# A change to a kernel

A Trainium2 kernel in raw Bass. Each change is traced through the code before it is run; then its result is given, and at the end why.

## The inputs

From the reference program:

~~~python
kernel_name = 'mk_flamingo_gated_d4_seqx_r4_c07a69'
~~~

The reference program's inputs, by name, type and shape:

~~~text
x: float32 [32, 112, 256]
ctx_1024: float32 [32, 375, 256]
mask_BxS2_bk0: bool [32, 375]
mask_BxSxS2_fk0: float32 [32, 112, 375]
mask_BxS2_bf1: bool [32, 375]
mask_BxSxS2_ik1: int32 [32, 112, 375]
g_xattn: float32 [4]
g_ffn: float32 [4]
L0_xattn_Wq: float32 [256, 256]
L0_xattn_bq: float32 [256]
L0_xattn_Wk: float32 [256, 256]
L0_xattn_bk: float32 [256]
L0_xattn_Wo: float32 [256, 256]
L0_xattn_bo: float32 [256]
L0_ffn_Wr: float32 [256, 8]
L0_ffn_norm_w: float32 [8, 256]
L0_ffn_Wg: float32 [8, 256, 512]
L0_ffn_Wu: float32 [8, 256, 512]
L0_ffn_Wd: float32 [8, 512, 256]
L0_ffn_f_norm: float32 [256]
L0_ffn_fWg: float32 [256, 128]
L0_ffn_fWu: float32 [256, 128]
L0_ffn_fWd: float32 [128, 256]
L1_ffn_ew: float32 [6, 3]
L1_ffn_act_w: float32 [6]
L1_ffn_We: float32 [20, 256, 256]
L1_ffn_be: float32 [20, 256]
L1_ffn_Wq: float32 [6, 256, 256]
L1_ffn_Wk: float32 [6, 256, 256]
L1_ffn_Wv: float32 [6, 256, 256]
L1_ffn_Wo: float32 [6, 256, 256]
L1_ffn_ln_g: float32 [256]
L1_ffn_ln_b: float32 [256]
L2_xattn_Wq: float32 [256, 256]
L2_xattn_bq: float32 [256]
L2_xattn_Wk: float32 [256, 256]
L2_xattn_bk: float32 [256]
L2_xattn_Wv: float32 [256, 256]
L2_xattn_bv: float32 [256]
L2_xattn_Wo: float32 [256, 256]
L2_xattn_bo: float32 [256]
L2_ffn_ternary_weight: int32 [256, 256]
L2_ffn_bias: float32 [256]
L2_ffn_act_scale: float32 []
L3_xattn_gamma: float32 [256]
L3_xattn_beta: float32 [256]
L3_ffn_router_w: float32 [8, 256]
L3_ffn_router_b: float32 [8]
L3_ffn_expert_weights: float32 [8, 256, 256]
~~~

## The kernel

This version passes the check below. Parts that the changes do not touch are left out, as marked.

~~~python
import concourse.bass as bass
from concourse import mybir
from contextlib import contextmanager
from itertools import count as counter
F32 = mybir.dt.float32
U32 = mybir.dt.uint32
I32 = mybir.dt.int32
U8 = mybir.dt.uint8
ALU = mybir.AluOpType
ACT = mybir.ActivationFunctionType
AX = mybir.AxisListType
B, S, D, L = 32, 112, 256, 375
P = 128
DC = D // P
# ... lines 15 to 26 left out
def sb(nc, name, shape, dtype):
    return nc.alloc_sbuf_tensor(f"{name}_{next(SERIAL)}", shape, dtype)
# ... lines 29 to 56 left out
def opening_loads(k, w, o, sp):
    def load_x(j):
        sp.dma_start(k.x_sb[:, 2 * j:2 * j + 2, :], k.inputs["x"][:, 2 * j:2 * j + 2, :]).then_inc(k.x_loaded[j], 16)
    def load_ctx_t(j):
        sp.dma_start(w.ctx_t[:, j, :, :], k.ctx_t_dram[j]).then_inc(w.ctx_t_loaded[j], 16)
# ... lines 62 to 80 left out
def opening_constants(k, w, o, s, pool):
# ... lines 82 to 85 left out
    pool.memset(k.half[:, :], 0.5)
# ... lines 87 to 107 left out
def opening_vectors(k, w, o, s, dve, query_bias):
    def norm(j):
        dve.tensor_scalar(w.xn[:, j, :], batch(k.x_sb, j), w.mean_var[:, j, 0:1], w.rstd[:, j:j + 1], ALU.subtract, ALU.mult).then_inc(s["normed"], 1)
# ... lines 111 to 118 left out
    for j in range(2):
        norm(j)
    dve.wait_ge(o.s["product_ready"], 1)
    dve.tensor_scalar(w.a0[:, :, :], k.ps[:, o.PRODUCT:o.PRODUCT + 2, 0:D], -1.0, None, ALU.mult).then_inc(o.s["a_copied"], 1)
    dve.wait_ge(o.s["columns_ready"], 1)
    dve.tensor_scalar(w.c0[:, :], k.ps[:, o.COLUMNS, 0:DC], -1.0, None, ALU.mult).then_inc(o.s["columns_copied"], 1)
    dve.tensor_scalar(w.wqk, k.ps[0:S, o.BIAS, D:2 * D], -1.0, None, ALU.mult).then_inc(o.s["columns_copied"], 1)
    dve.tensor_scalar(w.bqbk[:, :], k.ps[0:S, o.BIAS, 0:1], -1.0, None, ALU.mult).then_inc(o.s["columns_copied"], 1)
    for j in range(2, 4):
        norm(j)
    dve.wait_ge(o.s["columns_copied"], 3)
    dve.wait_ge(s["normed"], 4)
    for j in range(4):
        query_bias(j)
# ... lines 133 to 135 left out
def opening_products(k, o, pe):
# ... lines 137 to 150 left out
        pe.matmul(k.ps[0:S, o.BIAS, 0:1], k.ones[:, 0:S], o.bqk[:, c:c + 1], start=c == 0, stop=c == DC - 1)
    for c in range(DC):
        mm = pe.matmul(k.ps[0:S, o.BIAS, D:2 * D], o.bk[:, c:c + 1].broadcast_to([P, S]), o.wq[:, c, :], start=c == 0, stop=c == DC - 1)
# ... lines 154 to 160 stand in the diff
        w.a0 = sb(nc, "a0", [P, DC, D], F32)
        w.wo_t = sb(nc, "wo_t", [P, DC, D], F32)
        w.c0 = sb(nc, "c0", [P, DC], F32)
        w.bqbk = sb(nc, "bqbk", [S, 1], F32)
        w.gbo = sb(nc, "gbo", [S, D], F32)
        w.ctx_t = sb(nc, "ctx_t", [P, CT, DC, L], F32)
        w.wo_loaded = sem(nc, "wo_loaded")
        w.ctx_t_loaded = [sem(nc, f"ctx_t{j}_loaded") for j in range(CT)]
        stats = w.stats = sb(nc, "stats", [S, B, 6], F32)
        mean_var = w.mean_var = sb(nc, "mean_var", [S, B, 2], F32)
# ... lines 171 to 178 stand in the diff
        probs = sb(nc, "probs", [S, LAG, L], F32)
        neg_top = sb(nc, "neg_top", [S, LAG], F32)
# ... lines 181 to 184 left out
        XNT, Q, SCORE, PT, ATT, OUT = 0, 1, 2, 4, 5, 6
        TOKENS, ROUTED = 10, 3 * G
        XT = 256
        LOGITS, PLACES = (k.ps[0:S, ATT, 256 + i * G * E:256 + (i + 1) * G * E] for i in range(2))
        GROUP = 4
        fill = k.queue.rearrange("(n p r) d -> n p (r d)", n=k.zero_dmas, p=P)
        names = ("stats_done mean_done eps_added rstd_done normed bias_added xn_transposed xn_t_copied q_done q_copied qbk_done mask_copied masks_done "
                 "scores_done logits_done probs_done probs_transposed probs_t_copied att_done att_copied out_done inv_done gain_done residual_done")
        s = {n: sem(nc, n) for n in names.split()}
        o = Fields()
        opening_storage(k, o)
# ... lines 196 to 202 stand in the diff
                opening_loads(k, w, o, sp)
                sp.wait_ge(o.s["zeros_ready"], 1)
                for j in range(CT, B):
                    sp.wait_ge(s["scores_done"], j - CT + 1)
                    sp.dma_start(w.ctx_t[:, j % CT, :, :], k.ctx_t_dram[j]).then_inc(w.ctx_t_loaded[j % CT], 16)
                    if j == 2 * CT:
# ... lines 209 to 212 left out
                    if 2 * CT < j <= 2 * CT + E:
                        sp.dma_start(m.norm[:, j - 2 * CT - 1, :], (k.inputs["L0_ffn_norm_w"][j - 2 * CT - 1])).then_inc(m.s["norms_loaded"], 16)
                    if j == CT:
# ... lines 216 to 218 left out
                    for n in range(2 * (j - CT - 1), min(2 * (j - CT), k.zero_dmas)):
                        if j > CT:
# ... lines 221 to 224 left out
            def _(pool):
                def norm_scale(g):
                    cut = slice(g * GROUP, (g + 1) * GROUP)
                    pool.wait_ge(s["mean_done"], (g + 1) * GROUP)
                    pool.tensor_scalar(var_eps[:, cut], mean_var[:, cut, 1], LN_EPS, None, ALU.add).then_inc(s["eps_added"], 1)
                    pool.wait_ge(s["eps_added"], g + 1)
                    pool.tensor_tensor(rstd[:, cut], var_eps[:, cut], k.neg_half[0:S, 0:GROUP], ALU.pow).then_inc(s["rstd_done"], 1)
                def copy_mask(j):
# ... lines 233 to 236 left out
                    pool.tensor_copy(mask_f[:, j % 2, :], w.pad[0:S, j * L:(j + 1) * L]).then_inc(s["mask_copied"], 1)
# ... lines 238 to 244 left out
                def add_bias(j):
# ... lines 246 to 248 left out
                    pool.wait_ge(s["normed"], j + 1)
                    pool.tensor_tensor(x, x, w.gbo[:, :], ALU.add).then_inc(s["bias_added"], 1)
                def scatter(j):
                    g, turn = divmod(j - 20, G)
# ... lines 253 to 259 left out
                masks(0)
                norm_scale(1)
# ... lines 262 to 268 stand in the diff
                        pool.iota(m.base_i[:, :], pattern=[[CAPACITY, E]], base=0, channel_multiplier=0).then_inc(m.s["iota_ready"], 1)
                    add_bias(j)
                    if j + 1 < B:
                        masks(j + 1)
                    n, turn = divmod(j - 8, HB)
# ... lines 274 to 280 left out
                token_half_scales(k, m, pool, GH * LAST)
# ... lines 282 to 287 left out
            def _(dve):
                def statistics(j):
                    if GROUP <= j < 2 * NB and j % 2 == 0:
# ... lines 291 to 296 left out
                def norm(j):
                    dve.wait_ge(s["rstd_done"], j // GROUP + 1)
                    dve.wait_ge(s["mean_done"], j + 1)
                    if j >= XR:
                        dve.wait_ge(s["xn_transposed"], j - XR + 1)
                    dve.tensor_scalar(xn[:, j % XR, :], batch(k.x_sb, j), mean_var[:, j, 0:1], rstd[:, j:j + 1], ALU.subtract, ALU.mult).then_inc(s["normed"], 1)
                def query_bias(j):
                    if j >= 2:
                        dve.wait_ge(s["qbk_done"], j - 1)
                    dve.tensor_tensor_reduce(out=weighted[:, j % 2, :], in0=xn[:, j % XR, :], in1=w.wqk, scale=1.0, scalar=w.bqbk[:, :],
                                             op0=ALU.mult, op1=ALU.add, accum_out=qbk[:, j:j + 1]).then_inc(s["qbk_done"], 1)
                def mask_scores(j):
                    u, v = j % 2, j % LAG
                    dve.wait_ge(s["scores_done"], j + 1)
# ... lines 311 to 313 left out
                    dve.tensor_tensor_reduce(out=probs[:, v, :], in0=k.ps[0:S, SCORE + u, 0:L], in1=add[:, u, :], scale=1.0, scalar=BIG,
# ... lines 315 to 333 left out
                opening_vectors(k, w, o, s, dve, query_bias)
                for j in range(B + LAG + 1):
                    if j == 0:
                        for i in range(GROUP, 2 * GROUP):
# ... lines 338 to 349 left out
                        token_rows(k, m, t, dve, g, PLACES)
                    if j < B:
# ... lines 352 to 361 stand in the diff
                        out_statistics(j - LAG - 1)
                        out_mean(j - LAG - 1)
# ... lines 364 to 367 left out
                    g, turn = divmod(j - 22, G)
# ... lines 369 to 379 left out
                            dve.tensor_scalar(m.fwg[:, c, :], m.fwg[:, c, :], m.f_norm[:, c:c + 1], None, ALU.mult).then_inc(m.s["gate_scaled"], 1)
                shared_vectors(k, m, t, q, dve, PLACES)
# ... lines 382 to 401 stand in the diff
                    act.wait_ge(s["logits_done"], j + 1)
                    act.activation(probs[:, v, :], probs[:, v, :], ACT.Exp, bias=neg_top[:, v:v + 1], scale=-1.0,
                                   accum_out=row_sum[:, j:j + 1]).then_inc(s["probs_done"], 1)
                def copy_probs_t(j):
# ... lines 406 to 409 left out
                    act.activation(probs_t[:, u, :, :], k.ps[0:KR, PT, 0:KC * S].rearrange("p (c q) -> p c q", c=KC), ACT.Copy).then_inc(s["probs_t_copied"], 1)
                def copy_att(j):
                    u = j % 2
                    act.wait_ge(s["att_done"], j + 1)
                    if j >= 2:
                        act.wait_ge(s["out_done"], j - 1)
# ... lines 416 to 440 stand in the diff
                        copy_probs_t(j - 2)
                    if j < B:
# ... lines 443 to 447 left out
                    if j == 20:
                        act.wait_ge(m.s["shared_loaded"], 80)
                        for c in range(DC):
                            act.activation(m.fwu[:, c, :], m.fwu[:, c, :], ACT.Copy, scale=m.f_norm[:, c:c + 1]).then_inc(m.s["up_scaled"], 1)
                shared_scalars(k, t, q, act)
            @block.tensor
            def _(pe):
                def transpose_xn(j):
                    pe.wait_ge(s["normed"], j + 1)
                    if j:
                        pe.wait_ge(s["xn_t_copied"], j)
# ... lines 459 to 484 stand in the diff
                    pe.wait_ge(s["probs_done"], j + 1)
                    if j:
                        pe.wait_ge(s["probs_t_copied"], j)
                    for r in range(KC):
                        mm = pe.transpose(k.ps[0:KR, PT, r * S:(r + 1) * S], probs[:, j % LAG, r * KR:(r + 1) * KR], k.ident[0:S, 0:S])
# ... lines 490 to 496 stand in the diff
                        mm = pe.transpose(k.ps[:, XNT, XT + c * S:XT + (c + 1) * S], t.xr[b // G][:, b % G, c * P:(c + 1) * P], k.ident[0:S, 0:S])
                    mm.then_inc(t.s["transposed"], 1)
                def token_logits(b):
                    g, i = divmod(b, G)
                    n, at = divmod(b, HB)
                    pe.wait_ge(s["att_copied"], b + TOKENS - 2)
# ... lines 503 to 524 left out
                def project_out(j):
# ... lines 526 to 529 left out
                    if j >= 2:
                        pe.wait_ge(s["residual_done"], j - 1)
                    for c in range(DC):
# ... lines 533 to 548 stand in the diff
                        project_out(j - 3)
                    if j < B:
                        scores(j)
# ... lines 552 to 556 left out
                    if 0 <= j - TOKENS < ROUTED:
                        token_logits(j - TOKENS)
# ... lines 559 to 589 left out
def first_routed_norm(k, r, act, j):
    act.wait_ge(r.shifts_done, 1)
    act.activation(r.xn[:, j, :], batch(k.x_sb, j), ACT.Identity, bias=r.shift[:, j:j + 1], scale=r.rstd[:, j:j + 1]).then_inc(r.normed, 1)
def routed_transpose(k, r, pe, j):
    pe.wait_ge(r.normed, j + 1)
# ... lines 595 to 597 left out
        mm = pe.transpose(k.ps[:, R_XT + j % 2, a * S:(a + 1) * S], r.xn[:, j % NB, a * P:(a + 1) * P], k.ident[0:S, 0:S])
    mm.then_inc(r.transposed, 1)
def routed_copy(k, r, act, j):
    act.wait_ge(r.transposed, j + 1)
    act.activation(r.xn_t[:, :, j * S:(j + 1) * S], k.ps[:, R_XT + j % 2, 0:DC * S].rearrange("p (a t) -> p a t", a=DC), ACT.Copy).then_inc(r.xt_copied, 1)
def routed_logits(k, r, pe, t):
# ... lines 604 to 606 left out
    for c in range(DC):
        mm = pe.matmul(k.ps[:, R_LOGITS, t * E3:(t + 1) * E3], r.xn_t[:, c, t * P:(t + 1) * P], r.rw_t[:, c, :], start=c == 0, stop=c == DC - 1)
    mm.then_inc(r.logits_done, 1)
def routed_pieces(j):
    first = j * S
    out = []
    while first < (j + 1) * S:
        t, p = divmod(first, P)
# ... lines 615 to 621 left out
def routed_storage(k, r):
# ... lines 623 to 637 left out
    r.xn_t = sb(nc, "xn_t", [P, DC, B * S], F32)
    r.means_negated = sem(nc, "means_negated")
    r.shifts_done = sem(nc, "shifts_done")
    r.normed = sem(nc, "normed")
# ... lines 642 to 652 left out
MASKED_CT, MASKED_MR = 4, 3
def masked_storage(k, e):
    nc = k.nc
    e.mask_in = sb(nc, "mask_in", [S, MASKED_MR, 2, L], I32)
    e.ctx_t = sb(nc, "ctx_t", [P, MASKED_CT, DC, L], F32)
    e.gamma = sb(nc, "gamma", [S, D], F32)
    e.beta = sb(nc, "beta", [S, D], F32)
    e.ctx_t_loaded = [sem(nc, f"ctx_t{j}_loaded") for j in range(MASKED_CT)]
# ... lines 661 to 671 left out
def load_masked_ctx_t(k, e, sp, j):
    sp.dma_start(e.ctx_t[:, j % MASKED_CT, :, :], k.ctx_t_dram[j]).then_inc(e.ctx_t_loaded[j % MASKED_CT], 16)
# ... lines 674 to 683 left out
def masked_attention(k, r, e):
# ... lines 685 to 688 left out
    CT, MR, LAG, XR, AHEAD = MASKED_CT, MASKED_MR, 3, 4, 10
    with stage(nc):
        xn = sb(nc, "xn", [S, XR, D], F32)
        xn_t = sb(nc, "xn_t", [P, 2, DC, S], F32)
# ... lines 693 to 701 left out
        mask_in, ctx_t, gamma, beta = e.mask_in, e.ctx_t, e.gamma, e.beta
# ... lines 703 to 706 left out
        XNT, SCORE, PT, OUT = 0, 2, 4, 6
        GROUP = 4
# ... lines 709 to 713 left out
        with nc.Block() as block:
            @block.sync
            def _(sp):
                for j in range(CT, B):
                    sp.wait_ge(s["scores_done"], j - CT + 1)
# ... lines 719 to 728 left out
            def _(pool):
                def add_beta(j):
# ... lines 731 to 733 left out
                    pool.wait_ge(s["normed"], j + 1)
# ... lines 735 to 761 left out
            def _(dve):
                def norm(j):
                    dve.wait_ge(e.s["rstd_done"], j // GROUP + 1)
                    dve.wait_ge(e.s["mean_done"], j + 1)
                    if j >= XR:
                        dve.wait_ge(s["xn_transposed"], j - XR + 1)
                    dve.tensor_scalar(xn[:, j % XR, :], batch(k.x_sb, j), e.mean_var[:, j, 0:1], e.rstd[:, j:j + 1], ALU.subtract, ALU.mult).then_inc(s["normed"], 1)
                def mask_scores(j):
                    u, v = j % 2, j % LAG
                    dve.wait_ge(s["scores_done"], j + 1)
# ... lines 772 to 774 left out
                    dve.scalar_tensor_tensor(kept[:, u, :], add[:, u, :], 0.0, k.ps[0:S, SCORE + u, 0:L], ALU.is_equal, ALU.mult).then_inc(s["kept_done"], 1)
# ... lines 776 to 825 left out
            def _(act):
                def add_mask(j):
# ... lines 828 to 833 left out
                    act.activation(add[:, u, :], size[:, u, :], ACT.Relu, bias=masked[:, :], scale=-MASKED).then_inc(s["add_done"], 1)
                def copy_xn(j):
                    u = j % 2
                    act.wait_ge(s["xn_transposed"], j + 1)
                    if j >= 2:
                        act.wait_ge(s["scores_done"], j - 1)
                    act.activation(xn_t[:, u, :, :], k.ps[:, XNT + u, 0:DC * S].rearrange("p (c q) -> p c q", c=DC), ACT.Copy,
                                   scale=-SCALE).then_inc(s["xn_t_copied"], 1)
# ... lines 842 to 846 left out
                def copy_probs_t(j):
# ... lines 848 to 851 left out
                    act.activation(probs_t[:, u, :, :], k.ps[0:KR, PT + u, 0:KC * S].rearrange("p (c q) -> p c q", c=KC), ACT.Copy).then_inc(s["probs_t_copied"], 1)
# ... lines 853 to 885 left out
            def _(pe):
                def transpose_xn(j):
                    u = j % 2
                    pe.wait_ge(s["normed"], j + 1)
                    if j >= 2:
                        pe.wait_ge(s["xn_t_copied"], j - 1)
                    for c in range(DC):
                        mm = pe.transpose(k.ps[:, XNT + u, c * S:(c + 1) * S], xn[:, j % XR, c * P:(c + 1) * P], k.ident[0:S, 0:S])
                    mm.then_inc(s["xn_transposed"], 1)
                def scores(j):
                    u = j % 2
                    pe.wait_ge(s["xn_t_copied"], j + 1)
                    pe.wait_ge(e.ctx_t_loaded[j % CT], 16 * (j // CT + 1))
# ... lines 899 to 902 left out
                    mm.then_inc(s["scores_done"], 1)
# ... lines 904 to 922 left out
                for j in range(B + LAG):
# ... lines 924 to 927 left out
                    if j == B + 1:
                        pe.wait_ge(s["xn_t_copied"], B)
# ... lines 930 to 943 left out
NODES, HEADS, HD = 6, 8, D // 8
EDGES = 20
PAIR = 2
PS = PAIR * S
# ... lines 948 to 984 left out
GH = 2
HB = G // GH
HS = HB * S
ROWS = E * CAPACITY
TILES = 4
UR = TILES * P
# ... lines 991 to 1001 left out
    w.norm = sb(nc, "norm", [P, E, DC], F32)
# ... lines 1003 to 1033 left out
def token_sizes(k, w, pool, g):
    cut = slice(g * G, (g + 1) * G)
    pool.wait_ge(w.s["vars_scaled"], GH * (g + 1))
    pool.tensor_tensor(w.r_inv[:, cut], w.var_eps[:, cut], k.half[0:S, 0:G], ALU.pow).then_inc(w.s["sizes_done"], 1)
    pool.wait_ge(w.s["xr_scales_done"], GH * (g + 1))
# ... lines 1039 to 1046 left out
def routing_storage(k, w, net):
# ... lines 1048 to 1089 left out
    names = ("normed transposed xt_copied logits_done logits_taken logits_read exps_done routes_done places_done places_read dve_step put_ready self_added")
# ... lines 1091 to 1094 left out
def linked(t, dve, ins):
    t.steps += 1
    ins.then_inc(t.s["dve_step"], 1)
# ... lines 1098 to 1100 left out
def token_norm(k, w, t, dve, x):
    g, j = divmod(x, G)
    dve.wait_ge(w.s["xr_scales_done"], x // HB + 1)
    dve.tensor_scalar(t.xr[g][:, j, :], k.x_sb[:, x, :], w.mean_var[:, x, 0:1], w.xr_scale[:, x:x + 1], ALU.subtract, ALU.mult).then_inc(t.s["normed"], 1)
# ... lines 1105 to 1115 left out
def token_pick(k, w, t, dve, g):
# ... lines 1117 to 1120 left out
    for j in range(G):
        ins = dve.max(t.best[:, j, :], t.probs[:, j, :])
    linked(t, dve, ins)
    for j in range(G):
        ins = dve.max_index(t.best_at[:, j, :], t.best[:, j, :], t.probs[:, j, :])
    linked(t, dve, ins)
    linked(t, dve, dve.tensor_copy(t.best_f, t.best_at))
    for r in range(TOP_K):
        ins = dve.tensor_tensor(t.route[:, r, :, :], w.iota[:, :].unsqueeze(1).broadcast_to([S, G, E]), each(t.best_f[:, :, r], E), ALU.is_equal)
    linked(t, dve, ins)
# ... lines 1131 to 1140 left out
        mm = pe.matmul(at[:, (j + 1) * E:G * E].rearrange("p (g e) -> p g e", e=E), k.ones[0:S, 0:S],
                       t.routes[:, j, :].unsqueeze(1).broadcast_to([S, G - 1 - j, E]), start=False, stop=j == G - 2)
    mm.then_inc(t.s["places_done"], 1)
def token_rows(k, w, t, dve, g, at):
# ... lines 1145 to 1147 left out
    ins = dve.scalar_tensor_tensor(t.place, place_ps, float(CAPACITY - 1), w.base[:, :].unsqueeze(1).broadcast_to([S, G, E]), ALU.min, ALU.add)
    linked(t, dve, ins)
    dve.tensor_tensor(w.counts[:, :], w.counts[:, :], t.group_count, ALU.add).then_inc(t.s["places_read"], 1)
    for i, v in enumerate((t.place, t.late)):
        for r in range(TOP_K):
            ins = dve.tensor_tensor(t.picked[:, i, r, :, :], t.route[:, r, :, :], v, ALU.mult)
    linked(t, dve, ins)
# ... lines 1155 to 1157 left out
def token_scatter(k, t, pool, g, n):
    j, r = divmod(n, TOP_K)
# ... lines 1160 to 1163 left out
def token_gains(k, w, t, dve, g):
# ... lines 1165 to 1172 left out
    for r in range(TOP_K):
        ins = dve.tensor_tensor(w.coef[:, r, cut], t.best[:, :, r], t.kept, ALU.mult)
    linked(t, dve, ins)
    linked(t, dve, dve.tensor_tensor(t.coef_sum, w.coef[:, 0, cut], w.coef[:, 1, cut], ALU.add))
    linked(t, dve, dve.tensor_scalar(t.coef_sum, t.coef_sum, tg, None, ALU.add))
    linked(t, dve, dve.tensor_tensor(t.self_gain, t.coef_sum, w.r_inv[:, cut], ALU.mult))
def token_self(k, t, dve, x):
# ... lines 1180 to 1189 stand in the diff
    q.LOGITS = k.ps[0:S, q.LOGITS_BANK, 0:G * E]
    names = "last_transposed last_copied gate_done gated_done up_done hidden_done down_done added"
    q.s = {n: sem(nc, n) for n in names.split()}
LAST = B // G - 1
def shared_scatters(k, w, t, pool):
    token_half_scales(k, w, pool, GH * (LAST + 1) - 1)
# ... lines 1196 to 1200 left out
def shared_vectors(k, w, t, q, dve, PLACES):
    s = q.s
    def hide(n):
        g, h = divmod(n, GH)
        if n == 0:
            dve.wait_ge(q.free["mask_copied"], B)
# ... lines 1207 to 1210 left out
        dve.tensor_tensor(q.hidden[:, g % 2, h, :], q.gated[:, h, :], k.ps[:, q.UP, 0:HS], ALU.mult).then_inc(s["hidden_done"], 1)
    def add_shared(n):
        g, h = divmod(n, GH)
        for j in range(h * HB, (h + 1) * HB):
            x = k.x_sb[:, g * G + j, :]
            pair, u = divmod(g * G + j, 2)
# ... lines 1217 to 1250 left out
def shared_scalars(k, t, q, act):
    s = q.s
    def copy(n):
        h, c = divmod(n, DC)
        act.wait_ge(s["last_transposed"], n + 1)
        act.activation(q.last_t[:, h, c, :], k.ps[:, q.XT + n % 2, 0:HS], ACT.Copy).then_inc(s["last_copied"], 1)
    def gelu(n):
# ... lines 1258 to 1260 left out
        act.activation(q.gated[:, n % GH, :], k.ps[:, q.GATE, 0:HS], ACT.Gelu).then_inc(s["gated_done"], 1)
# ... lines 1262 to 1268 left out
    for n in range(2, GH * (LAST + 1)):
        gelu(n)
def shared_products(k, w, t, q, pe, PLACES):
    s = q.s
    xr_t = t.xr_t + [q.last_t[:, h, :, :] for h in range(GH)]
    def transpose(n):
        h, c = divmod(n, DC)
        if n == 0:
# ... lines 1277 to 1283 stand in the diff
            pe.wait_ge(t.s["normed"], G * LAST + h * HB + i + 1)
            mm = pe.transpose(k.ps[:, q.XT + n % 2, i * S:(i + 1) * S], t.xr[LAST][:, h * HB + i, c * P:(c + 1) * P], k.ident[0:S, 0:S])
        mm.then_inc(s["last_transposed"], 1)
    def route_rows(h):
        pe.wait_ge(s["last_copied"], DC * (h + 1))
        if h == 0:
            pe.wait_ge(q.free["probs_t_copied"], B)
        for i in range(HB):
            j = h * HB + i
            for c in range(DC):
                mm = pe.matmul(q.LOGITS[:, j * E:(j + 1) * E], q.last_t[:, h, c, i * S:(i + 1) * S], w.wr[:, c, :], start=c == 0, stop=c == DC - 1)
            mm.then_inc(t.s["logits_done"], 1)
    def gate_and_up(n):
        if n == 0:
            pe.wait_ge(q.free["logits_done"], B)
            pe.wait_ge(w.s["gate_scaled"], DC)
            pe.wait_ge(w.s["up_scaled"], DC)
        if n >= GH * LAST:
            pe.wait_ge(s["last_copied"], DC * (n - GH * LAST + 1))
        for bank, weights, read, done in ((q.GATE, w.fwg, "gated_done", "gate_done"), (q.UP, w.fwu, "hidden_done", "up_done")):
            if n:
                pe.wait_ge(s[read], n)
            for c in range(DC):
                mm = pe.matmul(k.ps[:, bank, 0:HS], weights[:, c, :], xr_t[n][:, c, :], start=c == 0, stop=c == DC - 1)
            mm.then_inc(s[done], 1)
    def down(n):
        g, h = divmod(n, GH)
        pe.wait_ge(s["hidden_done"], n + 1)
        if n == 0:
            pe.wait_ge(q.free["residual_done"], B)
# ... lines 1314 to 1325 left out
    pe.wait_ge(q.free["att_copied"], B)
# ... lines 1327 to 1331 left out
    for h in range(GH):
# ... lines 1333 to 1338 left out
    for n in range(4, GH * (LAST + 1)):
        gate_and_up(n)
        down(n - 1)
    down(GH * (LAST + 1) - 1)
def run_experts(k, w, t, net):
    nc = k.nc
    UNITS_E = CAPACITY // UR
    N = E * UNITS_E
    with stage(nc):
        rows = sb(nc, "rows", [P, 2, TILES, D], F32)
        rows_t = sb(nc, "rows_t", [P, 2, DC, UR], F32)
        gated = sb(nc, "gated", [P, 2, UR], F32)
        hidden = sb(nc, "hidden", [P, 2, FC, UR], F32)
        out = sb(nc, "out", [P, 2, TILES, D], F32)
        rows_in = [sem(nc, f"rows{u}_in") for u in range(2)]
        rows_out = [sem(nc, f"rows{u}_out") for u in range(2)]
        names = "transposed rows_copied gate_done gated_done up_done hidden_done down_done out_copied"
        s = {n: sem(nc, n) for n in names.split()}
        RT, GATE, UP, DOWN = 0, 2, 4, 6
        with nc.Block() as block:
            @block.sync
            def _(sp):
                for scattered in t.scattered:
                    sp.wait_ge(scattered, 16 * G * TOP_K)
                for u in range(N + 2):
                    if u < N:
                        if u >= 2:
                            sp.wait_ge(s["transposed"], u - 1)
                        sp.dma_start(rows[:, u % 2, :, :], k.queue[u * UR:(u + 1) * UR, :].rearrange("(p t) d -> p t d", p=P)).then_inc(rows_in[u % 2], 16)
# ... lines 1368 to 1407 left out
            def _(act):
                def copy_rows(u):
# ... lines 1410 to 1414 left out
                    for c in range(DC):
                        ins = act.activation(rows_t[:, u % 2, c, :], k.ps[:, RT + c, :], ACT.Copy, scale=w.norm[:, u // UNITS_E, c:c + 1])
                    ins.then_inc(s["rows_copied"], 1)
                copy_rows(0)
                for n in range(N * FC):
# ... lines 1420 to 1422 left out
                    act.activation(gated[:, n % 2, :], k.ps[:, GATE + n % 2, :], ACT.Gelu).then_inc(s["gated_done"], 1)
# ... lines 1424 to 1426 left out
            def _(dve):
# ... lines 1428 to 1433 left out
                for n in range(N * FC):
# ... lines 1435 to 1439 left out
                    dve.tensor_tensor(hidden[:, u % 2, f, :], gated[:, n % 2, :], k.ps[:, UP + n % 2, :], ALU.mult).then_inc(s["hidden_done"], 1)
# ... lines 1441 to 1486 left out
def gathered_attention(k, w, net):
# ... lines 1488 to 1490 left out
    CT, MR, LAG, XR, FR = 4, 3, 3, 4, 5
# ... lines 1492 to 1496 left out
    with stage(nc):
        mask_in = sb(nc, "mask_in", [S, MR, 2, L], F32)
        ctx_t = sb(nc, "ctx_t", [P, CT, DC, L], F32)
# ... lines 1500 to 1507 left out
        xn_t = sb(nc, "xn_t", [P, 2, DC, S], F32)
# ... lines 1509 to 1517 left out
        XNT, SCORE, PT, OUT, PRODUCT, BIAS = 0, 1, 3, 4, 6, 7
# ... lines 1519 to 1528 left out
        ctx_t_loaded = [sem(nc, f"ctx_t{j}_loaded") for j in range(CT)]
        mask_loaded = [sem(nc, f"mask{j}_loaded") for j in range(MR)]
        with nc.Block() as block:
            @block.sync
            def _(sp):
# ... lines 1534 to 1537 left out
                def load_ctx_t(j):
                    if j >= CT:
                        sp.wait_ge(s["scores_done"], j - CT + 1)
                    sp.dma_start(ctx_t[:, j % CT, :, :], k.ctx_t_dram[j]).then_inc(ctx_t_loaded[j % CT], 16)
# ... lines 1542 to 1587 left out
            def _(dve):
# ... lines 1589 to 1600 left out
                def norm(j):
                    dve.wait_ge(s["rstd_done"], j + 1)
                    dve.wait_ge(s["mean_done"], j + 1)
                    if j >= XR:
                        dve.wait_ge(s["xn_transposed"], j - XR + 1)
                    dve.tensor_scalar(xn[:, j % XR, :], batch(k.x_sb, j), mean_var[:, j, 0:1], rstd[:, j:j + 1], ALU.subtract, ALU.mult).then_inc(s["normed"], 1)
# ... lines 1607 to 1672 left out
            def _(act):
# ... lines 1674 to 1685 left out
                def copy_xn(j):
                    u = j % 2
                    act.wait_ge(s["xn_transposed"], j + 1)
                    if j >= 2:
                        act.wait_ge(s["scores_done"], j - 1)
                    act.activation(xn_t[:, u, :, :], k.ps[:, XNT, 0:DC * S].rearrange("p (c q) -> p c q", c=DC), ACT.Copy,
                                   scale=-SCALE).then_inc(s["xn_t_copied"], 1)
# ... lines 1693 to 1730 left out
                def transpose_xn(j):
                    pe.wait_ge(s["normed"], j + 1)
                    if j >= 1:
                        pe.wait_ge(s["xn_t_copied"], j)
                    for c in range(DC):
                        mm = pe.transpose(k.ps[:, XNT, c * S:(c + 1) * S], xn[:, j % XR, c * P:(c + 1) * P], k.ident[0:S, 0:S])
                    mm.then_inc(s["xn_transposed"], 1)
# ... lines 1738 to 1825 left out
VW = 32
UNIT = 4
UNITS = H2 // UNIT
QSCALE = HD2 ** -0.5
PARITIES = 2
PAD = 1e30
def many_headed_storage(k, m):
    nc = k.nc
    m.wq_t, m.wk_t, m.wv_t, m.wo_t = (k.ctx_sb[:, i, 0:DC, :] for i in range(4))
    m.ctx_t = [k.ctx_sb[:, i, :, :].rearrange("p r d -> p (r d)")[:, 0:DC * L].rearrange("p (c l) -> p c l", c=DC) for i in (4, 5)]
# ... lines 1836 to 1846 left out
    norm = k.ctx_sb[0:S, 2, 2, :]
# ... lines 1848 to 1852 left out
def searched_network(k, w, m):
    nc = k.nc
    edges = searched_edges()
    with stage(nc):
# ... lines 1857 to 1877 left out
        EVEN, ODD, SCORE, PT = 0, 1, 2, 6
# ... lines 1879 to 1904 left out
        with nc.Block() as block:
# ... lines 1906 to 2114 left out
            def _(act):
# ... lines 2116 to 2129 left out
                def with_bias(out, bank, bias, c):
                    for a in range(DC):
                        ins = act.activation(out[:, a, :], k.ps[:, bank, a * PS:(a + 1) * PS], ACT.Identity, bias=bias[:, c, a:a + 1])
# ... lines 2133 to 2179 left out
            def _(pe):
# ... lines 2181 to 2250 left out
                def scores(m):
# ... lines 2252 to 2257 left out
                    for b in range(PAIR):
                        for q in range(HQ):
                            for r in range(4):
                                rows = slice(r * HD, (r + 1) * HD)
# ... lines 2262 to 2265 left out
                def attend(m):
# ... lines 2267 to 2270 left out
                    for b in range(PAIR):
                        pe.wait_ge(s["probs_t_copied"], PAIR * m + b + 1)
                        for h in range(HEADS):
                            rows = slice(h % 4 * HD, (h % 4 + 1) * HD)
# ... lines 2275 to 2317 left out
    f.bias = sb(nc, "bias", [1, 2 * D], F32)
# ... lines 2319 to 2348 left out
def many_headed_attention(k, w, f):
    nc = k.nc
    with stage(nc):
        w.v = sb(nc, "v", [KR, 2, KC, H2, VW], F32)
        stats, mean_var, var_eps, rstd, xn = w.stats, w.mean_var, w.var_eps, w.rstd, w.xn
        xn_t = sb(nc, "xn_t", [P, DC, S], F32)
        q_t = sb(nc, "q_t", [P, 2, DC, PARITIES, S], F32)
# ... lines 2356 to 2363 left out
        RING, SMALL, ATT = 6, 6, 7
# ... lines 2365 to 2377 left out
        with nc.Block() as block:
# ... lines 2379 to 2416 left out
                        pool.tensor_scalar(xn[:, u, :], x, mean_var[:, u, 0:1], rstd[:, u:u + 1], ALU.subtract, ALU.mult).then_inc(s["normed"], 1)
# ... lines 2418 to 2428 left out
            def _(dve):
# ... lines 2430 to 2454 left out
                def mask_q(j, n):
# ... lines 2456 to 2458 left out
                    for a in range(DC):
                        for r in range(PARITIES):
                            ins = dve.tensor_scalar(q_t[:, j % 2, a, r, :], late(S)[:, a, :], w.q_scale[:, r:r + 1], w.q_bias[:, a, r:r + 1], ALU.mult, ALU.add)
# ... lines 2462 to 2478 left out
                def norm_att(j):
# ... lines 2480 to 2485 left out
                    half = H2 // DC
                    for a in range(DC):
                        heads = slice(a * half, (a + 1) * half)
                        ins = dve.tensor_tensor(att[:, a * P:(a + 1) * P].rearrange("p (h r e) -> p r h e", h=UNIT, r=2),
# ... lines 2490 to 2534 left out
            def _(act):
# ... lines 2536 to 2542 left out
                def copy_xn(j):
                    act.wait_ge(s["xn_transposed"], j + 1)
                    if j:
                        act.wait_ge(s["q_done"], j)
                    act.activation(xn_t[:, :, :], late(S), ACT.Copy).then_inc(s["xn_t_copied"], 1)
                def copy_k(j, a):
                    act.wait_ge(s["k_done"], DC * j + a + 1)
                    for r in range(PARITIES):
                        ins = act.activation(k_t[:, j % 2, a, r, :], k.ps[:, SMALL, 0:L], ACT.Identity, bias=w.k_bias[:, a, r:r + 1], scale=w.k_keep[:, r:r + 1])
# ... lines 2552 to 2606 left out
            def _(pe):
                def scores(n):
# ... lines 2609 to 2618 left out
                    for h in range(UNIT):
                        rows = slice(h * VW, (h + 1) * VW)
# ... lines 2621 to 2635 left out
                def shifted(n):
# ... lines 2637 to 2642 left out
                    for r in range(KC):
                        for h in range(UNIT):
                            rows = slice(h * VW, (h + 1) * VW)
# ... lines 2646 to 2671 left out
                def project_q(j):
                    pe.wait_ge(s["xn_t_copied"], j + 1)
                    if j >= 3:
                        pe.wait_ge(s["residual_done"], j - 2)
                    for a in range(DC):
                        for c in range(DC):
                            mm = pe.matmul(late(S)[:, a, :], w.wq_t[:, c, a * P:(a + 1) * P], xn_t[:, c, :], start=c == 0, stop=c == DC - 1)
                    mm.then_inc(s["q_done"], 1)
                def transpose_xn(j):
                    if j >= 2:
                        pe.wait_ge(s["normed"], j - 1)
                    pe.wait_ge(s["q_masked"], j)
                    for a in range(DC):
                        mm = pe.transpose(late(S)[:, a, :], xn[:, j % 2, a * P:(a + 1) * P], k.ident[0:S, 0:S])
                    mm.then_inc(s["xn_transposed"], 1)
# ... lines 2687 to 2757 left out
def ternary_layer(k, f, e, r):
    nc = k.nc
    PAIRS = B // 2
    AHEAD = 6
    XT, OUT, OUTS = 0, 2, 4
    with nc.cleanup_on_exit():
# ... lines 2764 to 2769 left out
        nan = sb(nc, "nan", [P, 2, 2 * DC * S], U32)
        with nc.Block() as block:
# ... lines 2772 to 2792 left out
            def _(act):
                def normalise(p):
# ... lines 2795 to 2797 left out
                    for u in range(2):
                        j = 2 * p + u
                        ins = act.activation(normal[:, p % 4, u, :], k.x_sb[:, j, :], ACT.Identity, bias=f.shift[:, j:j + 1], scale=f.gain[:, j:j + 1])
# ... lines 2801 to 2877 left out
def routed_layer(k, r):
    nc = k.nc
    with stage(nc):
        xn, xn_t = r.xn, r.xn_t
# ... lines 2882 to 2901 left out
        with nc.Block() as block:
# ... lines 2903 to 2916 left out
            def _(dve):
# ... lines 2918 to 2924 left out
                def norm(j):
                    dve.wait_ge(r.rstd_done, j // NB + 1)
                    dve.wait_ge(r.mean_done, j + 1)
                    dve.wait_ge(r.transposed, j - XN + 1)
                    dve.tensor_scalar(xn[:, j % XN, :], batch(k.x_sb, j), r.mean_var[:, j, 0:1], r.rstd[:, j:j + 1], ALU.subtract, ALU.mult).then_inc(r.normed, 1)
# ... lines 2930 to 2947 left out
                def find_places(g):
                    dve.wait_ge(s["best_found"], ROUTES[g + 1])
                    for j in range(ROUTES[g], ROUTES[g + 1]):
                        ins = dve.max_index(best_at[:, j, :], best[:, j, :], probs[:, j, :])
# ... lines 2952 to 3075 left out
        k.half = sb(nc, "half", [P, 16], F32)
# ... lines 3077 to 3090 left out
        k.ps = nc.alloc_psum_tensor("ps", [P, 8, 512], F32)
# ... lines 3092 to 3129 left out
ROW = 768
# ... lines 3131 to 3153 left out
def kernel(**inputs):
# ... lines 3155 to 3168 left out
    ctx_t = _by_row(_np.asarray(inputs["ctx_1024"]).transpose(0, 2, 1)).reshape(B, DC, P, L).transpose(0, 2, 1, 3).reshape(B, P, DC * L)
    ctx_t = _np.ascontiguousarray(_np.pad(ctx_t, ((0, 0), (0, 0), (0, ROW - DC * L))))
# ... lines 3171 to 3180 left out
~~~

## The check

Each version is built for the chip and then run in the instruction-level simulator with its race detector on. The run must end, and the outputs must be finite and agree with the reference within bounds. A version can fail by a data race, a semaphore race, a deadlock, NaN or inf, wrong values, a read of memory that it has not written, or a refusal by the build. The simulator fills memory that was never written with NaN and refuses most reads of bytes that still belong to an earlier tile.

## Change 1, to the kernel above

~~~diff
--- before.py
+++ after.py
@@ -154,7 +154,7 @@
     mm.then_inc(o.s["columns_ready"], 1)
 def first_attention(k, m, t):
     nc = k.nc
-    CT, XR, AHEAD, LAG = 4, 4, 10, 3
+    CT, XR, AHEAD, LAG = 4, 5, 10, 3
     with stage(nc):
         w = Fields()
         w.pad = sb(nc, "pad", [P, B * L], U8)
@@ -171,8 +171,8 @@
         var_eps = w.var_eps = sb(nc, "var_eps", [S, B], F32)
         rstd = w.rstd = sb(nc, "rstd", [S, B], F32)
         xn = w.xn = sb(nc, "xn", [S, XR, D], F32)
-        xn_t = sb(nc, "xn_t", [P, 2, DC, S], F32)
-        q_t = sb(nc, "q_t", [P, 2, DC, S], F32)
+        xn_t = sb(nc, "xn_t", [P, 2, DC, PAIR * S], F32)
+        q_t = sb(nc, "q_t", [P, 2, DC, PAIR * S], F32)
         qbk = sb(nc, "qbk", [S, B], F32)
         mask_f = sb(nc, "mask_f", [S, 2, L], F32)
         add = sb(nc, "add", [S, 2, L], F32)
@@ -196,7 +196,7 @@
         w.wqk = o.wk[0:S, 0, :]
         weighted = o.wq[0:S, :, :]
         q = Fields()
-        shared_storage(k, q, w.pad, s)
+        shared_storage(k, q, w.pad, w.ctx_t, s)
         with nc.Block(no_gpsimd_drain=True) as block:
             @block.sync
             def _(sp):
@@ -262,7 +262,7 @@
                 for j in range(B):
                     if j + 1 < B:
                         copy_mask(j + 1)
-                    if j % GROUP == 2 and j // GROUP + 2 < B // GROUP:
+                    if j % GROUP == 1 and j // GROUP + 2 < B // GROUP:
                         norm_scale(j // GROUP + 2)
                     if j == 4:
                         pool.iota(m.iota_i[:, :], pattern=[[1, E]], base=0, channel_multiplier=0).then_inc(m.s["iota_ready"], 1)
@@ -352,10 +352,10 @@
                         mask_scores(j)
                     if 0 <= j - LAG + 1 < B:
                         row_gain(j - LAG + 1)
-                    if j + XR < B:
-                        norm(j + XR)
-                        dve.wait_ge(s["normed"], j + XR + 1)
-                        query_bias(j + XR)
+                    for i in range(j + XR if j else GROUP, min(j + XR + 1, B)):
+                        norm(i)
+                        dve.wait_ge(s["normed"], i + 1)
+                        query_bias(i)
                     for i in range(2 * GROUP if j == 0 else j + AHEAD, min(j + AHEAD + 1, B)):
                         statistics(i)
                     if 0 <= j - LAG - 1:
@@ -382,20 +382,19 @@
             @block.scalar
             def _(act):
                 def copy_xn(j):
-                    u = j % 2
+                    p, i = divmod(j, PAIR)
                     act.wait_ge(s["xn_transposed"], j + 1)
-                    if j >= 2:
-                        act.wait_ge(s["q_done"], j - 1)
-                    act.activation(xn_t[:, u, :, :], k.ps[:, XNT, 0:DC * S].rearrange("p (c q) -> p c q", c=DC), ACT.Copy).then_inc(s["xn_t_copied"], 1)
-                def copy_q(j):
-                    u = j % 2
-                    act.wait_ge(s["q_done"], j + 1)
-                    if j == 0:
+                    if p >= 2:
+                        act.wait_ge(s["q_done"], p - 1)
+                    act.activation(xn_t[:, p % 2, :, i * S:(i + 1) * S], k.ps[:, XNT, 0:DC * S].rearrange("p (c q) -> p c q", c=DC), ACT.Copy).then_inc(s["xn_t_copied"], 1)
+                def copy_q(p):
+                    act.wait_ge(s["q_done"], p + 1)
+                    if p == 0:
                         act.wait_ge(o.s["columns_copied"], 1)
-                    if j >= 2:
-                        act.wait_ge(s["scores_done"], j - 1)
+                    if p >= 2:
+                        act.wait_ge(s["scores_done"], PAIR * (p - 1))
                     for a in range(DC):
-                        ins = act.activation(q_t[:, u, a, :], k.ps[:, Q, a * S:(a + 1) * S], ACT.Identity, bias=w.c0[:, a:a + 1])
+                        ins = act.activation(q_t[:, p % 2, a, :], k.ps[:, Q, a * PAIR * S:(a + 1) * PAIR * S], ACT.Identity, bias=w.c0[:, a:a + 1])
                     ins.then_inc(s["q_copied"], 1)
                 def exp(j):
                     v = j % LAG
@@ -416,25 +415,25 @@
                     act.activation(att_t[:, u, :, :], k.ps[:, ATT, 0:DC * S].rearrange("p (c q) -> p c q", c=DC), ACT.Copy).then_inc(s["att_copied"], 1)
                 def copy_xt(b):
                     act.wait_ge(t.s["transposed"], b + 1)
-                    act.wait_ge(s["xn_transposed"], min(b + TOKENS + 3, B))
+                    act.wait_ge(s["xn_transposed"], min(b + TOKENS + 4, B))
                     n, i = divmod(b, HB)
                     act.activation(t.xr_t[n][:, :, i * S:(i + 1) * S], k.ps[:, XNT, XT:XT + DC * S].rearrange("p (c q) -> p c q", c=DC), ACT.Copy).then_inc(t.s["xt_copied"], 1)
                 def load_ctx(j):
                     act.wait_ge(s["att_done"], j - NB + 1)
                     act.dma_start(k.ctx_sb[:, j % NB, :, :], k.inputs["ctx_1024"][j % B]).then_inc(k.ctx_first[j % NB], 16)
                 opening_gates(k, o, act)
-                copy_xn(0)
-                copy_xn(1)
+                for j in range(3):
+                    copy_xn(j)
                 copy_q(0)
                 for j in range(B + LAG):
                     if j < NB - 2:
                         act.dma_start(k.ctx_sb[:, j + 2, :, :], k.inputs["ctx_1024"][j + 2]).then_inc(k.ctx_first[j + 2], 16)
-                    if j + 2 < B:
-                        copy_xn(j + 2)
+                    if j + 3 < B:
+                        copy_xn(j + 3)
                     if 0 <= j - TOKENS < ROUTED:
                         copy_xt(j - TOKENS)
-                    if j + 1 < B:
-                        copy_q(j + 1)
+                    if j % PAIR and j + 1 < B:
+                        copy_q((j + 1) // PAIR)
                     if 18 <= j and (j - 18) % G == 0:
                         token_exp(k, t, act, (j - 18) // G)
                     if 0 <= j - 2 < B:
@@ -459,26 +458,26 @@
                     for c in range(DC):
                         mm = pe.transpose(k.ps[:, XNT, c * S:(c + 1) * S], xn[:, j % XR, c * P:(c + 1) * P], k.ident[0:S, 0:S])
                     mm.then_inc(s["xn_transposed"], 1)
-                def project_q(j):
-                    u = j % 2
-                    pe.wait_ge(s["xn_t_copied"], j + 1)
-                    if j:
-                        pe.wait_ge(s["q_copied"], j)
+                def project_q(p):
+                    pe.wait_ge(s["xn_t_copied"], PAIR * (p + 1))
+                    if p:
+                        pe.wait_ge(s["q_copied"], p)
                     else:
                         pe.wait_ge(o.s["a_copied"], 1)
                         pe.wait_ge(o.s["columns_copied"], 3)
                     for a in range(DC):
                         for c in range(DC):
-                            mm = pe.matmul(k.ps[:, Q, a * S:(a + 1) * S], w.a0[:, c, a * P:(a + 1) * P], xn_t[:, u, c, :], start=c == 0, stop=c == DC - 1)
+                            mm = pe.matmul(k.ps[:, Q, a * PAIR * S:(a + 1) * PAIR * S], w.a0[:, c, a * P:(a + 1) * P], xn_t[:, p % 2, c, :], start=c == 0, stop=c == DC - 1)
                     mm.then_inc(s["q_done"], 1)
                 def scores(j):
                     u = j % 2
-                    pe.wait_ge(s["q_copied"], j + 1)
+                    p, i = divmod(j, PAIR)
+                    pe.wait_ge(s["q_copied"], p + 1)
                     pe.wait_ge(w.ctx_t_loaded[j % CT], 16 * (j // CT + 1))
                     if j >= 2:
                         pe.wait_ge(s["logits_done"], j - 1)
                     for c in range(DC):
-                        mm = pe.matmul(k.ps[0:S, SCORE + u, 0:L], q_t[:, u, c, :], w.ctx_t[:, j % CT, c, :], start=c == 0, stop=c == DC - 1)
+                        mm = pe.matmul(k.ps[0:S, SCORE + u, 0:L], q_t[:, p % 2, c, i * S:(i + 1) * S], w.ctx_t[:, j % CT, c, :], start=c == 0, stop=c == DC - 1)
                     mm.then_inc(s["scores_done"], 1)
                 def transpose_probs(j):
                     u = j % 2
@@ -490,7 +489,7 @@
                     mm.then_inc(s["probs_transposed"], 1)
                 def transpose_token(b):
                     pe.wait_ge(t.s["normed"], b + 1)
-                    pe.wait_ge(s["xn_t_copied"], min(b + TOKENS + 2, B))
+                    pe.wait_ge(s["xn_t_copied"], min(b + TOKENS + 3, B))
                     if b:
                         pe.wait_ge(t.s["xt_copied"], b)
                     for c in range(DC):
@@ -533,16 +532,17 @@
                         mm = pe.matmul(k.ps[0:S, OUT + j % 2, 0:D], att_t[:, u, c, :], w.wo_t[:, c, :], start=c == 0, stop=c == DC - 1)
                     mm.then_inc(s["out_done"], 1)
                 opening_products(k, o, pe)
-                transpose_xn(0)
-                transpose_xn(1)
-                project_q(0)
+                for j in range(3):
+                    transpose_xn(j)
+                    if j == 1:
+                        project_q(0)
                 for j in range(B + LAG):
                     if 0 <= j - TOKENS < ROUTED:
                         transpose_token(j - TOKENS)
-                    if j + 2 < B:
-                        transpose_xn(j + 2)
-                    if j + 1 < B:
-                        project_q(j + 1)
+                    if j + 3 < B:
+                        transpose_xn(j + 3)
+                    if j % PAIR and j + 1 < B:
+                        project_q((j + 1) // PAIR)
                     if 0 <= j - 2 < B:
                         transpose_probs(j - 2)
                     if 0 <= j - 3 < B:
@@ -1180,10 +1180,12 @@
     g, j = divmod(x, G)
     at = k.x_sb[:, x, :]
     dve.scalar_tensor_tensor(at, t.xr[g][:, j, :], t.self_gain[:, j:j + 1], at, ALU.mult, ALU.add).then_inc(t.s["self_added"], 1)
-def shared_storage(k, q, pad, free):
+def shared_storage(k, q, pad, ctx_t, free):
     nc = k.nc
-    q.last_t = sb(nc, "last_t", [P, GH, DC, HS], F32)
-    q.gated = sb(nc, "gated", [P, GH, HS], F32)
+    room = ctx_t[:, :, :, :].rearrange("p t c l -> p (t c l)")
+    rows, half = GH * DC * HS, GH * HS
+    q.last_t = room[:, 0:rows].rearrange("p (h c s) -> p h c s", h=GH, c=DC)
+    q.gated = room[:, rows:rows + half].rearrange("p (h s) -> p h s", h=GH)
     q.hidden = pad[:, 0:4 * 2 * GH * HS].bitcast(F32).rearrange("p (u h s) -> p u h s", u=2, h=GH)
     q.free = free
     q.XT, q.GATE, q.UP, q.LOGITS_BANK, q.DOWN = 0, 2, 3, 4, 6
@@ -1277,7 +1279,7 @@
             pe.wait_ge(q.free["xn_t_copied"], B)
             pe.wait_ge(t.s["xt_copied"], G * LAST)
         if n == 1:
-            pe.wait_ge(q.free["q_copied"], B)
+            pe.wait_ge(q.free["q_copied"], B // PAIR)
         if n >= 2:
             pe.wait_ge(s["last_copied"], n - 1)
         for i in range(HB):
~~~

### Trace

1. Hunks in order.
 - XR goes 4 to 5, so `xn` is a ring of five.
 - `xn_t` and `q_t` become [P, 2, DC, 224].
 - `shared_storage` receives `w.ctx_t`.
 - Pool calls `norm_scale` at j % 4 == 1 instead of 2.
 - DVE runs `norm` and `query_bias` five ahead, two of them at j = 0.
 - ACT `copy_xn` fills half of a pair slot, and `copy_q(p)` works per pair.
 - `copy_xt` waits for b + TOKENS + 4, and ACT runs three ahead.
 - PE `project_q(p)` and `scores` use pair slots, and `transpose_token` waits for b + TOKENS + 3.
 - The PE opening and loop run three transposes ahead.
 - `last_t` and `gated` become views of `ctx_t`.
 - The tail wait on `q_copied` is B // PAIR.

2. Shapes in bank Q (bank 1). a = 1 writes columns 224:448, below 512 fp32, so each matmul stays in one bank. The group for a = 1 starts after a = 0 has stopped, and `start` clears bits, not data, as the Trainium skill's PSUM page states, so the a = 0 values remain. The moving operand `xn_t[:, p % 2, c, :]` is [128, 224] and the output is [128, 224]. `copy_q` reads 224 and writes 224. The score operand `i * S:(i + 1) * S` is 112 wide, matching S output partitions. All legal.

3. Is something else alive in the newly used columns of bank 1? The printed loop banks are XNT 0, Q 1, SCORE 2 and 3, PT 4, ATT 5, OUT 6 and 7. The opening's bank numbers are left out, but `project_q(0)` waits for `a_copied` 1 and `columns_copied` 3, and its `xn_t_copied` wait comes after `opening_gates` in ACT order. Nothing printed is exposed.

4. Slot reuse in `xn_t`. `copy_xn(4)` has p = 2 and waits `q_done` 1, so `project_q(0)` has read slot 0. `copy_xn(31)` has p = 15 and waits 14, which covers `project_q(13)`. On the read side, `project_q(p)` waits `xn_t_copied` 2(p + 1); p = 1 needs 4, the copies of 2 and 3. Ordered both ways.

5. Slot reuse in `q_t`. `copy_q(2)` waits `scores_done` 2, covering scores 0 and 1 that used slot 0. `copy_q(15)` waits 28, covering scores 26 and 27, the readers of pair 13. `scores(j)` waits `q_copied` j // 2 + 1. The Q bank itself: `project_q(p)` waits `q_copied` p. Closed.

6. Opening order. PE runs transposes 0 and 1, `project_q(0)`, then transpose 2. ACT runs copies 0, 1, 2, then `copy_q(0)`. Transpose 2 needs `normed` 3, from `norm(2)`, which DVE issues after `product_ready` and `columns_ready`. Those come from `opening_products`, earlier on PE. `project_q(0)` needs copies 0 and 1 only. No circle.

7. Loop order, j = 0. PE transpose 3 needs `normed` 4, given by `opening_vectors`. `scores(0)` needs `q_copied` 1. DVE masks 0, then norms 4 and 5; `norm(5)` waits `xn_transposed` 1.
 At j = 1, PE transpose 4 needs `normed` 5 from DVE trip 0. `project_q(1)` needs `xn_t_copied` 4 from ACT trip 0. ACT `copy_q(1)` needs `q_done` 2. `scores(1)` needs `q_copied` 1.
 At j = 15, transpose 18 needs `normed` 19 (DVE trip 13), `project_q(8)` needs copies to 17 (ACT trip 14) and `q_copied` 8 (ACT trip 13). ACT `copy_q(8)` needs `scores_done` 14, from PE trip 13.
 At j = 29, `project_q(15)` and `copy_q(15)` are the last, while the last transpose, 31, is at j = 28. Every dependency points to an earlier trip or an earlier place in the trip.

8. The `xn` ring. `norm(j)` waits `xn_transposed` j - 4, so transpose j - 5 has read the slot. The other reader, `query_bias(j - 5)`, is on DVE. Before `norm(9)`, `query_bias(8)` had waited `qbk_done` 7, which includes number 4. At the tail, j = 26 gives `norm(31)` and j = 27 gives an empty range. At j = 0, range(4, 6) neither skips nor repeats a batch.

9. Bank 0 shared with the token transposes. At trip j, b = j - 10. `transpose_token(b)` waits `xn_t_copied` j + 3, so `copy_xn(j + 2)` has left the bank. ACT `copy_xt(b)` waits `xn_transposed` j + 4, so PE's `transpose_xn(j + 3)` is finished. PE then re-enters bank 0 at trip j + 1 through a token transpose that waits `xt_copied` b + 1. First case, b = 0, j = 10: waits 13 and 14. At b = 19, j = 29, both are clamped to 32 and met. The collision rule of the Trainium skill's PSUM page is respected.

10. Does the earlier `norm_scale` lock Pool? At j = 1, `norm_scale(2)` waits `mean_done` 12, the product of `statistics(11)` at the end of DVE trip 1. Before it DVE needs `mask_scores(1)`, whose mask was issued by `masks(1)` in Pool trip 0, and `norm(6)`, needing `rstd_done` 2 from `norm_scale(1)`. At j = 21, `norm_scale(7)` needs `statistics(31)` of DVE trip 21. `norm(26)` there needs `rstd_done` 7, from `norm_scale(6)` at Pool trip 17. The first user of each group, `norm(8)` at DVE trip 3, comes later.
 A DVE wait in trips 9, 13, 17 or 21 on a token scale that Pool issues later in the same trip would lock. The lines placing `token_half_scales` and `token_norm` are left out. `divmod(j - 8, HB)` is all that is printed, so this stays a residual risk.

11. The `ctx_t` reuse. ROUTED = 3 * G with the tail starting at G * LAST gives G = 8, HB = 4, HS = 448. `rows` = 2 * 2 * 448 = 1792 and `half` = 896, in total 2688 of 4 * 2 * 375 = 3000 floats. The two views are disjoint, and the splits (2, 2, 448) and (2, 448) match later indexing.
 Could `copy(0)` overwrite context still read by `scores(31)`? ACT's earlier `exp(31)` waits `logits_done` 32, behind DVE's `mask_scores(31)`, which waits `scores_done` 32. All context DMAs were awaited by scores. `gated` is written after that `exp(31)` on the same ACT stream. Ordered.
 Each half of `last_t` is written by its copies before `route_rows` waits `last_copied` 2(h + 1). `gated` is written by gelu before `hide` reads it. No unwritten read.

12. Counts at the tail. `q_copied` rises once at p = 0 and once for each odd j from 1 to 29, 16 in all, equal to B // PAIR. `transpose(1)` then writes bank 1 safely. Space: growth is 1024 + 1792 + 1792 = 4608 bytes, against 7168 + 3584 bytes released.

13. Weighing. No fault follows from the printed lines. The riskiest new access is ACT's `copy(0)` into `ctx_t`, closed by `act.wait_ge(s["logits_done"], j + 1)` with j = 31. The remaining doubt is the hidden Pool and DVE token schedule around the moved `norm_scale`. The forecast is that the version ends with correct values.

Verdict before the run: it passes the check (chance of passing: 83 in 100).

### Result

The version passed the check. It also gave the right result on a Trainium2 chip.

## Why change 1 passed

A near version produced NaN or inf:

~~~text
NonfiniteError: ps has 28672 nan elements, 100%
~~~

From that version to this one:

~~~diff
--- before.py
+++ after.py
@@ -353,8 +353,8 @@
                     if 0 <= j - LAG + 1 < B:
                         row_gain(j - LAG + 1)
-                    if j + XR < B:
-                        norm(j + XR)
-                        dve.wait_ge(s["normed"], j + XR + 1)
-                        query_bias(j + XR)
+                    for i in range(j + XR if j else GROUP, min(j + XR + 1, B)):
+                        norm(i)
+                        dve.wait_ge(s["normed"], i + 1)
+                        query_bias(i)
                     for i in range(2 * GROUP if j == 0 else j + AHEAD, min(j + AHEAD + 1, B)):
                         statistics(i)
~~~

XR = 5 moves the in-loop norms five ahead, but `opening_vectors` still makes only batches 0 to 3. Batch 4 is therefore the easiest to lose. `for i in range(j + XR if j else GROUP, min(j + XR + 1, B)):` gives 4 and 5 at j = 0, then one batch per trip, with 31 at j = 26.

The near version runs `norm(j + XR)` at j = 0, which is `norm(5)`. It writes slot 0 and raises `normed` from 4 to 5, so slot 4 of `xn` is never written. `transpose_xn(4)` waits for `normed` 5, passes, and reads `xn[:, 4, ...]`. The simulator fills unwritten memory with NaN.

The two transposes fill 128 x 224 = 28672 elements of `k.ps`. That is exactly what `copy_xn(4)` reads, so it is the likely reporter, though the message names no instruction. DVE would also stand at `dve.wait_ge(s["normed"], 6)` with the count at 5, a hang behind the NaN that this run did not show.

The deciding rule comes from the code: a semaphore counts norms and does not name a batch, so count and index must advance together. The new `xn` reuse is ordered by `xn_transposed` j - 4. The pair slots are held by `q_done` p - 1 and by `scores_done` 2(p - 1).

The trace in hindsight. The forecast was right. Step 8 decided it: "range(4, 6) neither skips nor repeats a batch", together with step 7's match of `transpose_xn(4)` to `normed` 5 from DVE trip 0. It did not say that a skipped batch would still satisfy the count. Steps 3 and 10 left doubts on unprinted lines, the opening's banks and the token schedule on Pool and DVE; the pass settles both for the simulator, and the chip run gave the right result. Step 11 also leans on an unprinted increment, that of `logits_done` behind `mask_scores(31)`.

To carry over. When a ring's lookahead grows, list the batches made by the prologue and by the first loop trip: a counting semaphore can release the reader of a batch that was skipped.
